# A change to a kernel

A Trainium2 kernel in raw Bass. Each change is traced through the code before it is run; then its result is given, and at the end why.

## The inputs

From the reference program:

~~~python
kernel_name = 'mk_hybrid_d1_jaxref_r4_208a9e'
~~~

The reference program's inputs, by name, type and shape:

~~~text
L0_attn_a_x: float32 [4, 2048, 256]
L0_attn_a_w_qkv: float32 [256, 768]
L0_attn_a_w_proj: float32 [256, 256]
L0_attn_a_b_proj: float32 [256]
L0_attn_b_Wq: float32 [256, 256]
L0_attn_b_Wk: float32 [256, 256]
L0_attn_b_Wv: float32 [256, 256]
L0_attn_b_Wo: float32 [256, 256]
L0_ffn_CB: float32 [256, 256]
L0_ffn_SCB: float32 [256]
L0_ffn_bias: float32 [256]
~~~

## The kernel

This version passes the check below. Parts that the changes do not touch are left out, as marked.

~~~python
from contextlib import ExitStack, contextmanager
import numpy as np
import concourse.bass as bass
from concourse import mybir
F32 = mybir.dt.float32
BF16 = mybir.dt.bfloat16
ALU = mybir.AluOpType
ACT = mybir.ActivationFunctionType
AX = mybir.AxisListType.X
P = 128
B, S, C = 4, 2048, 256
H, D = 16, 16
HG = 4
NG = H // HG
STEPS = B * NG
KC = C // P
QG = 4
GW = S // QG
TG = GW // P
NT = S // P
WIN = 32
WQ = 64
# ... lines 23 to 28 stand in the diff
NEG = -1e30
LOWEST = -3e38
EPS = 1e-5
BUFS = 3
LOOPS = (STEPS - 1) // BUFS
Q_BLOCKS = [(0, 2, 0), (0, 2, 2), (2, 1, 4), (0, 1, 5)]
K_BLOCKS = [(0, 1, 0), (0, 1, 1), (1, 1, 2), (1, 1, 3), (0, 1, 4), (2, 1, 5)]
ROW_LOADS = len(Q_BLOCKS) + len(K_BLOCKS)
# ... lines 37 to 45 stand in the diff
    causal_q[:, GW - P:] = causal_kq.T
    kk = np.arange(P + 2 * WIN)[None, :]
    qq = np.arange(P)[:, None]
    mid = (kk - qq >= 0) & (kk - qq <= 2 * WIN)
    first, last = mid & (kk >= WIN), mid & (kk < P + WIN)
# ... lines 51 to 54 left out
    mid = (k - qq >= 0) & (k - qq <= 2 * WIN)
    first, last = mid & (k >= WIN), mid & (k < P - WIN)
# ... lines 57 to 60 left out
    idx = np.arange(S, dtype=f)
    scale = (f(1.0) / (np.power(f(10000.0), np.arange(0, D, 2, dtype=f) / f(D)) + np.finfo(f).eps)).astype(f)
# ... lines 63 to 69 stand in the diff
    def __init__(self, nc, ctx, first_sem, tag):
        self.nc, self.ctx, self.first_sem, self.tag, self.sems = nc, ctx, first_sem, tag, []
    def sb(self, name, shape, dt=F32):
        return self.ctx.enter_context(self.nc.sbuf_tensor(f"{self.tag}_{name}", shape, dt))
    def ps(self, name, shape):
        return self.ctx.enter_context(self.nc.psum_tensor(f"{self.tag}_{name}", shape, F32))
    def sem(self, name):
        s = self.ctx.enter_context(self.nc.semaphore(f"{self.tag}_{name}", num=self.first_sem + len(self.sems)))
        self.sems.append(s)
        return s
# ... lines 80 to 84 left out
def setup_phase(nc, dram, con, w):
    with ExitStack() as ctx:
# ... lines 87 to 90 left out
        turned = [m.ps(f"turned{k}", [P, 512]) for k in range(KC)]
        with nc.Block() as block:
# ... lines 93 to 112 left out
                dve.tensor_copy(w["ident_b"][:], w["ident"][:]).then_inc(done, 1)
                for k in range(KC):
                    dve.wait_ge(cb_turned, k + 1)
                    dve.tensor_copy(w["ffn"][:, k, :], turned[k][:, 0:C]).then_inc(done, 1)
            @block.tensor
            def _(pe):
                pe.wait_ge(loaded, 16 * 11)
                pe.wait_ge(cb_scaled, KC)
                for k in range(KC):
                    for n in range(KC):
                        last = pe.transpose(turned[k][:, n * P:(n + 1) * P], cb[:, n, k * P:(k + 1) * P], w["ident"][:])
# ... lines 124 to 130 stand in the diff
        X = m.sb("X", [P, NT, C])
        stats = m.sb("stats", [P, TG, 6])
# ... lines 133 to 136 left out
        xn = m.sb("xn", [P, 2, TG, C])
        t_bank = [m.ps(f"t_bank{k}", [P, GW]) for k in range(KC)]
        y_bank = [m.ps(f"y_bank{k}", [P, 2, C]) for k in range(2)]
        x_in = [m.sem(f"x_in{g}") for g in range(QG)]
        x_out = m.sem("x_out")
        consts_in, power_set = m.sem("consts_in"), m.sem("power_set")
        stats_done, mv_done, var_done, rstd_done = (m.sem(n) for n in ("stats_done", "mv_done", "var_done", "rstd_done"))
# ... lines 144 to 164 stand in the diff
                pos_sb = m.sb("pos", [P, S])
            if windows:
                v_pairs = [[(WQ * u, u) for u in (2 * p, 2 * p + 1)] for p in range(NW // 2)]
                ready = lambda g: [p for p in range(NW // 2) if min(QG - 1, (WQ * (2 * p + 1) + P - PAD - 1) // GW) == g]
# ... lines 169 to 190 left out
        def slots():
            for t in range(QG + len(stages) - 1):
                for n in reversed(range(len(stages))):
                    if 0 <= t - n < QG:
# ... lines 195 to 201 stand in the diff
                n += per.get(s, 0)
                if (s, gg) == (stage, g):
                    return n
        def biased_by(stage, g):
# ... lines 206 to 211 stand in the diff
                with nc.Block() as block:
                    yield b, block
                m.barrier_and_clear()
        with batches() as (b, block):
            @block.sync
            def _(sp):
                x_src, x_dst = src(b), dst(b) if dst else None
# ... lines 219 to 226 stand in the diff
                    if stage in ("project", "ffn"):
                        n_y += 2
                    if dst and stage == last_add:
                        sp.wait_ge(y_added, n_y)
                        sp.dma_start(x_dst[:, g * TG:(g + 1) * TG, :], X[:, g * TG:(g + 1) * TG, :]).then_inc(x_out, 16)
                        n_out += 1
                    if stage == "qkv":
                        for which in range(2):
                            for oc in range(2):
                                sp.wait_ge(low_done, n_qk + 1)
                                sp.wait_ge(mid_done, n_qk + 1)
                                sp.wait_ge(hi_done, n_qk + 1)
# ... lines 239 to 245 stand in the diff
                            for i, (_, u) in enumerate(v_pairs[p]):
                                sp.dma_start(scr["v"][b, :, :, u, :].rearrange("h p c -> p h c"),
                                             v_rows[:, n_v % 2, i].rearrange("p (g j) c -> p g (j c)", g=NG)
                                             ).then_inc(v_out[n_v % 2], 16)
                            n_v += 1
# ... lines 251 to 258 stand in the diff
                n_norm = n_y = n_qk = 0
                for stage, g in slots():
                    tiles = range(g * TG, (g + 1) * TG)
# ... lines 262 to 272 left out
                    if stage in norms:
# ... lines 274 to 277 left out
                        if n_norm:
                            dve.wait_ge(rstd_done, n_norm)
                        for i, t in enumerate(tiles):
                            dve.bn_stats(stats[:, i, :], X[:, t, :]).then_inc(stats_done, 1)
                        dve.wait_ge(stats_done, TG * (n_norm + 1))
                        for i in range(TG):
                            dve.bn_aggr(mv[:, i, :], stats[:, i, :]).then_inc(mv_done, 1)
# ... lines 285 to 319 stand in the diff
            def _(pool):
                n_norm = 0
# ... lines 322 to 328 left out
                for stage, g in slots():
                    if stage in norms:
# ... lines 331 to 337 left out
                        if stage == "norm_f":
                            pool.wait_ge(xn_done, TG * n_norm)
                            for t in range(g * TG, (g + 1) * TG):
                                last = pool.tensor_tensor(X[:, t, :], X[:, t, :], w["b_ffn"][:], ALU.add)
                            last.then_inc(biased, 1)
                    if stage == "qkv":
# ... lines 344 to 362 stand in the diff
                            else:
                                out = xT_q[:, k, PAD + g * GW:PAD + (g + 1) * GW]
                            act.activation(out, t_bank[k][:], ACT.Copy).then_inc(turned_out, 1)
                            n_turn += 1
# ... lines 367 to 378 stand in the diff
                            if n_v >= 2:
                                act.wait_ge(v_out[n_v % 2], 32 * (n_v // 2))
                            act.activation(v_rows[:, n_v % 2, :, :, 0:D],
                                           v_bank[n_v % 2][:].rearrange("p u (h d) -> p u h d", h=H),
                                           ACT.Copy).then_inc(v_copied, 1)
                            n_v += 1
# ... lines 385 to 394 stand in the diff
                            values(p)
            @block.tensor
            def _(pe):
                n_norm = n_turn = n_y = n_qk = n_v = 0
                def rows_product(n, lhs, weights):
                    for i in range(2):
                        for k in range(KC):
                            last = pe.matmul(y_bank[n % 2][:, i, :], lhs(i, k), weights[:, k, :],
                                             start=(k == 0), stop=(k == KC - 1))
# ... lines 404 to 415 stand in the diff
                        for i in range(2):
                            if n_y >= 2:
                                pe.wait_ge(y_added, n_y - 1)
# ... lines 419 to 435 stand in the diff
                            nonlocal n_v
                            if n_v >= 2:
                                pe.wait_ge(v_copied, n_v - 1)
# ... lines 439 to 445 left out
                        for i in range(4):
                            if n_qk >= 2:
                                pe.wait_ge(f_done, n_qk - 1)
                            for k in range(KC):
                                last = pe.matmul(qk_bank[n_qk % 2][:], w[w_qkv][:, k, i * P:(i + 1) * P],
                                                 xT_q[:, k, PAD + g * GW:PAD + (g + 1) * GW],
# ... lines 452 to 458 stand in the diff
def attention_phase(nc, con, w, scr, tag, windows, score_scale):
    KW = P + 2 * WIN
# ... lines 461 to 465 left out
    U = len(units)
    last_unit = {g: max(u for u in range(U) if units[u][0] == g) for g in range(QG)}
# ... lines 468 to 475 left out
    jobs_at = [[i for i in range(len(jobs)) if unit_of[i] == u] for u in range(U)]
    group_jobs = [sum(1 for x in jobs if x[0] <= g) for g in range(QG)]
    max_end = [unit_of[group_jobs[g] - 1] for g in range(QG)]
    with ExitStack() as ctx:
        m = Memory(nc, ctx, w["first_sem"], tag)
        QA = m.sb("QA", [P, BUFS, HG, SP_], BF16)
        KA = m.sb("KA", [P, BUFS, HG, SP_], BF16)
        VT = NW if windows else NT
# ... lines 484 to 497 stand in the diff
            mask_q = m.sb("mask_q", [P, 3, 2 * KW], BF16)
        else:
            mask_f = m.sb("mask_f", [P, P])
            mask_k = m.sb("mask_k", [P, P], BF16)
            mask_q = m.sb("mask_q", [P, GW])
            junk = m.sb("junk", [P, 2, GW], BF16)
        s_bank = m.ps("s_bank", [P, 2, 2, GW])
        m_bank = [m.ps(f"m_bank{i}", [P, GW]) for i in range(2)]
        o_bank = m.ps("o_bank", [P, GW])
        x_bank = m.ps("x_bank", [P, GW])
        setup, set_in = m.sem("setup"), m.sem("set_in")
        qk_in = [m.sem(f"qk_in{k}") for k in range(BUFS)]
        v_in = [m.sem(f"v_in{k}") for k in range(BUFS)]
        low_kept = m.sem("low_kept")
        low_in = [[m.sem(f"low_in{k}{g}") for g in range(QG)] for k in range(BUFS)]
        out_done = [m.sem(f"out_done{i}") for i in range(2)]
        s_done, exp_done, pv_done = m.sem("s_done"), m.sem("exp_done"), m.sem("pv_done")
# ... lines 515 to 521 stand in the diff
                    src = scr["qk"][which].rearrange("o h p d s -> (o h) (p d) s")
                    src = src[bass.ds(step * HG, HG), first * D:(first + n) * D, :]
                    sp.dma_start(dst[row * D:(row + n) * D, buf, :, PAD:PAD + S],
                                 src.rearrange("j r s -> r j s")).then_inc(arrived, 16)
        def load_v(sp, step, buf, arrived):
            src = scr["v"].rearrange("b g p u c -> (b g) p u c")[bass.ds(step, 1)]
            sp.dma_start(V[:, buf].rearrange("p u j c -> p (u j c)"),
                         src.rearrange("o p u c -> (o p) (u c)")).then_inc(arrived, 16)
# ... lines 530 to 554 stand in the diff
                dve.memset(o_bank[:], 0.0).then_inc(setup, 1)
                dve.wait_ge(setup, 4)
            @block.gpsimd
            def _(pool):
                for X in (QA, KA):
                    pool.memset(X[:, :, :, 0:PAD], 0.0).then_inc(low_done, 1)
# ... lines 561 to 565 left out
        def part_of_program(steps, loads, block, exp=True, first_max=0):
            K = len(steps)
# ... lines 568 to 586 left out
            def _(sp):
                n_low = n_out = 0
                for k in range(K):
# ... lines 590 to 595 left out
                    for u in range(U + 2):
                        for g in range(QG):
                            if has_max[k] and max_end[g] + 1 == u:
# ... lines 599 to 603 left out
                                sp.dma_start(QA[ROWS:ROWS + PARTS, max_buf[k], :, PAD + g * GW:PAD + (g + 1) * GW],
                                             kept).then_inc(low_in[k][g], 16)
# ... lines 606 to 616 stand in the diff
                        sp.wait_ge(qk_in[k], 16 * ROW_LOADS)
                        sp.wait_ge(v_in[k], 16)
                    if has_max[k]:
                        for g in range(QG):
# ... lines 621 to 660 stand in the diff
                    buf = exp_buf[k]
                    pe.wait_ge(exp_done, 2 * n_pv + 2)
# ... lines 663 to 679 left out
                def maxima(k, i):
                    nonlocal n_job
                    g, j, t, c, n = jobs[i]
                    buf = max_buf[k]
                    if n_job >= 2:
                        pe.wait_ge(m_free, n_job - 1)
                    bank = m_bank[n_job % 2]
                    q_tile = lambda t: QA[0:ROWS, buf, j, PAD + t * P:PAD + (t + 1) * P]
                    if windows:
                        v = 0 if t == 0 else 2 if t == QT - 2 else 1
                        pe.matmul(bank[:, 0:n], w["ident_b"][:], mask_q[:, v, :], start=True, stop=False)
                        for x in range(2):
                            last = pe.matmul(bank[:, x * KW:(x + 1) * KW], q_tile(t + x),
                                             KA[0:ROWS, buf, j, (t + x) * P:(t + x) * P + KW], start=False, stop=(x == 1))
                    else:
                        last = pe.matmul(bank[:, 0:n], q_tile(t), KA[0:ROWS, buf, j, PAD + c * GW:PAD + c * GW + n],
                                         start=True, stop=True)
                    last.then_inc(m_done, 1)
                    n_job += 1
# ... lines 699 to 724 stand in the diff
                                pe.transpose(x_bank[0:HG * TG, 0:P], top[:, g].rearrange("p j t -> p (j t)"),
                                             w["ident"][:]).then_inc(top_turned, 1)
            @block.scalar
            def _(act):
                n_half = n_pv = 0
                for k in range(K):
                    for u in range(U + 2):
                        if exp and u < U:
                            off = units[u][3]
                            for half in range(2):
# ... lines 735 to 737 left out
                                act.activation(probs[:, n_pv % 2, 2 * half:2 * half + 2, off:GW],
                                               s_bank[:, n_half % 2, :, off:GW], ACT.Exp,
                                               scale=score_scale).then_inc(exp_done, 1)
                                n_half += 1
                            n_pv += 1
                        for g in range(QG):
                            if exp and last_unit[g] + 1 == u:
# ... lines 745 to 752 stand in the diff
                                act.wait_ge(top_turned, n + 1)
                                if n >= 1:
                                    act.wait_ge(split_2, n)
                                act.activation(low[:], x_bank[0:HG * TG, 0:P], ACT.Copy, scale=-1.0).then_inc(low_done, 1)
            @block.vector
            def _(dve):
                n_job = 0
                for k in range(K):
                    for u in range(U + 3):
                        if has_max[k] and u < U:
                            for i in jobs_at[u]:
# ... lines 764 to 778 left out
                                if group_jobs[g] == i + 1:
                                    dve.wait_ge(m_free, n_job)
                                    if k:
                                        dve.wait_ge(top_turned, (k - 1) * QG + g + 1)
                                    dve.tensor_reduce(top[:, g], part[:, :, g * TG:(g + 1) * TG, :], AX,
                                                      ALU.max).then_inc(top_done, 1)
# ... lines 785 to 794 stand in the diff
                    for u in range(U + 2):
                        for g in range(QG):
                            n = k * QG + g
                            if has_max[k] and max_end[g] + 1 == u:
                                half = low_parts[:, n % 2]
                                pool.wait_ge(low_done, n + 1)
                                if n >= 2:
                                    pool.wait_ge(low_kept, 16 * (n - 1))
                                pool.tensor_copy(half[:, 0, :], low[:]).then_inc(split_1, 1)
                                pool.wait_ge(split_1, n + 1)
                                pool.tensor_tensor(rest[:], low[:], half[:, 0, :], ALU.subtract).then_inc(split_2, 1)
                                pool.wait_ge(split_2, n + 1)
                                pool.tensor_copy(half[:, 1, :], rest[:]).then_inc(split_3, 1)
# ... lines 808 to 820 stand in the diff
                for n in range(2):
# ... lines 822 to 839 left out
def program(nc, dram, con, out):
    with ExitStack() as ctx:
        def sb(name, shape, dt=F32):
            return ctx.enter_context(nc.sbuf_tensor(name, shape, dt))
        with nc.semaphore("lowest_free") as lowest:
            first_sem = lowest.num
        w = {"first_sem": first_sem, "qkv_a": sb("qkv_a", [P, KC, 3 * C]), "qkv_b": sb("qkv_b", [P, KC, 3 * C]),
             "proj_a": sb("proj_a", [P, KC, C]), "proj_b": sb("proj_b", [P, KC, C]), "ffn": sb("ffn", [P, KC, C]),
             "b_proj": sb("b_proj", [P, C]), "b_ffn": sb("b_ffn", [P, C]),
             "ident": sb("ident", [P, P]), "ident_b": sb("ident_b", [P, P], BF16)}
        x2 = nc.dram_tensor("x2", (B, S, C), F32, kind="Internal").ap()
        qk = [nc.dram_tensor(n, (B * 2, H // 2, PARTS, D, S), BF16, kind="Internal").ap() for n in ("q_parts", "k_parts")]
# ... lines 852 to 862 stand in the diff
        attention_phase(nc, con, w, {"qk": qk, "v": v_w, "attn": attn, "low": low}, "window", True, D ** -0.5)
# ... lines 864 to 870 left out
def kernel(**inputs):
# ... lines 872 to 876 left out
    arrays, dram, con = {}, {}, {}
    for short, name in _INS.items():
        a = _np.ascontiguousarray(inputs[name])
        arrays[f"in_{short}"] = a
        dram[short] = nc.dram_tensor(f"in_{short}", a.shape, _mybir.dt.from_np(a.dtype), kind="ExternalInput").ap()
    for name, a in constants().items():
        arrays[f"const_{name}"] = a
        con[name] = nc.dram_tensor(f"const_{name}", a.shape, _mybir.dt.from_np(a.dtype), kind="ExternalInput").ap()
# ... lines 885 to 888 left out
~~~

## The check

Each version is built for the chip and then run in the instruction-level simulator with its race detector on. The run must end, and the outputs must be finite and agree with the reference within bounds. A version can fail by a data race, a semaphore race, a deadlock, NaN or inf, wrong values, a read of memory that it has not written, or a refusal by the build. The simulator fills memory that was never written with NaN and refuses most reads of bytes that still belong to an earlier tile.

## Change 1, to the kernel above

~~~diff
--- before.py
+++ after.py
@@ -23,6 +23,7 @@
 NW = S // WQ
 PAD = WIN
 SP_ = S + 2 * PAD
+RING = 4
 PARTS = 3
 ROWS = 6 * D
 VW = D + 1
@@ -37,9 +38,6 @@
 def constants():
     f = np.float32
     ident = np.eye(P, dtype=f)
-    spread = np.zeros((P, P), f)
-    for j in range(HG):
-        spread[32 * j + D, 32 * j:32 * j + 32] = 1.0
     k, q = np.arange(P)[:, None], np.arange(P)[None, :]
     causal_kq = np.where(k > q, NEG, 0.0).astype(f)
     causal_q = np.zeros((P, GW), f)
@@ -63,7 +61,7 @@
     ang = (idx[:, None] * scale[None, :]).astype(f)
     pos = np.stack([np.sin(ang), np.cos(ang)], -1).reshape(S, D).astype(f)
     pos_t = np.ascontiguousarray(np.tile(pos.T, (P // D, 1)))
-    return {"ident": ident, "spread": spread, "causal_kq": causal_kq, "causal_q": causal_q,
+    return {"ident": ident, "causal_kq": causal_kq, "causal_q": causal_q,
             "win_q": np.ascontiguousarray(win_q.reshape(P, -1)), "win_k": np.ascontiguousarray(win_k.reshape(P, -1)),
             "pos_t": pos_t}
 class Memory:
@@ -124,7 +122,7 @@
                     last.then_inc(cb_turned, 1)
         m.barrier_and_clear()
 def token_phase(nc, dram, con, w, scr, tag, src, dst, attn_in, w_proj, b_proj, has_ffn, w_qkv, pos, windows):
-    stages = (["project"] if w_proj is not None else []) + (["norm_f", "ffn"] if has_ffn else []) + (
+    stages = (["turn_a", "project"] if w_proj is not None else []) + (["norm_f", "ffn"] if has_ffn else []) + (
         ["norm_q", "qkv"] if w_qkv is not None else [])
     with ExitStack() as ctx:
         m = Memory(nc, ctx, w["first_sem"], tag)
@@ -144,21 +142,22 @@
         xn_done, turned, turned_out = m.sem("xn_done"), m.sem("turned"), m.sem("turned_out")
         y_done, y_added, biased = m.sem("y_done"), m.sem("y_added"), m.sem("biased")
         if w_proj is not None:
-            at = m.sb("at", [P, KC, S])
+            at = m.sb("at", [P, NT, C])
+            xT_a = m.sb("xT_a", [P, KC, GW])
             at_in = [m.sem(f"at_in{g}") for g in range(QG)]
         if has_ffn:
             xT_f = m.sb("xT_f", [P, KC, GW])
         if w_qkv is not None:
             xT_q = m.sb("xT_q", [P, KC, SP_])
-            F = m.sb("F", [P, 2, GW])
-            R = m.sb("R", [P, 2, GW])
-            parts = m.sb("parts", [P, 2, PARTS, GW], BF16)
+            F = m.sb("F", [P, RING, GW])
+            R = m.sb("R", [P, RING, GW])
+            parts = m.sb("parts", [P, RING, PARTS, GW], BF16)
             v_rows = m.sb("v_rows", [P, 2, 2, H, VW])
             qk_bank = [m.ps(f"qk_bank{k}", [P, GW]) for k in range(2)]
             v_bank = [m.ps(f"v_bank{k}", [P, 2, C]) for k in range(2)]
             qk_done, f_done, hi_done, rest_done, mid_done, low_done = (
                 m.sem(n) for n in ("qk_done", "f_done", "hi_done", "rest_done", "mid_done", "low_done"))
-            parts_out = [m.sem(f"parts_out{i}") for i in range(2)]
+            parts_out = [m.sem(f"parts_out{i}") for i in range(RING)]
             v_done, v_copied = m.sem("v_done"), m.sem("v_copied")
             v_out = [m.sem(f"v_out{i}") for i in range(2)]
             if pos:
@@ -195,7 +194,7 @@
                         yield stages[n], t - n
         norms = [s for s in stages if s.startswith("norm")]
         Y = {"project": 2, "ffn": 2}
-        TURN = {"norm_f": KC, "norm_q": KC}
+        TURN = {"turn_a": KC, "norm_f": KC, "norm_q": KC}
         def upto(per, stage, g):
             n = 0
             for s, gg in slots():
@@ -206,6 +205,7 @@
             if stage == "project":
                 return g + 1
             return (QG if b_proj is not None else 0) + upto({"norm_f": 1}, "norm_f", g)
+        norm_turned = [upto(TURN, stage, g) for stage, g in slots() if stage in norms]
         @contextmanager
         def batches():
             with nc.Fori(0, B) as b:
@@ -219,8 +219,9 @@
                 for g in range(QG):
                     sp.dma_start(X[:, g * TG:(g + 1) * TG, :], x_src[:, g * TG:(g + 1) * TG, :]).then_inc(x_in[g], 16)
                     if w_proj is not None:
-                        sp.dma_start(at[:, :, g * GW:(g + 1) * GW],
-                                     attn_in(b)[:, :, g * GW:(g + 1) * GW]).then_inc(at_in[g], 16)
+                        for h in range(NG):
+                            sp.dma_start(at[:, g * TG:(g + 1) * TG, h * HG * D:(h + 1) * HG * D],
+                                         attn_in(b, h)[:, g * TG:(g + 1) * TG, :]).then_inc(at_in[g], 16)
                 n_qk = n_v = n_y = n_out = 0
                 last_add = "ffn" if has_ffn else "project"
                 for stage, g in slots():
@@ -239,7 +240,7 @@
                                 for part in range(PARTS):
                                     sp.dma_start(
                                         scr["qk"][which][b * 2 + oc, :, part, :, g * GW:(g + 1) * GW],
-                                        parts[:, n_qk % 2, part, :]).then_inc(parts_out[n_qk % 2], 16)
+                                        parts[:, n_qk % RING, part, :]).then_inc(parts_out[n_qk % RING], 16)
                                 n_qk += 1
                         for p in ready(g):
                             sp.wait_ge(v_copied, n_v + 1)
@@ -251,8 +252,9 @@
                 if n_out:
                     sp.wait_ge(x_out, 16 * n_out)
                 if n_qk:
+                    for i in range(RING):
+                        sp.wait_ge(parts_out[i], 16 * PARTS * (n_qk // RING))
                     for i in range(2):
-                        sp.wait_ge(parts_out[i], 16 * PARTS * (n_qk // 2))
                         sp.wait_ge(v_out[i], 32 * (n_v // 2))
             @block.vector
             def _(dve):
@@ -285,35 +287,36 @@
                         dve.wait_ge(rstd_done, n_norm + 1)
                         dve.wait_ge(mv_done, TG * (n_norm + 1))
                         if n_norm >= 2:
-                            dve.wait_ge(turned, KC * (n_norm - 1))
+                            dve.wait_ge(turned, norm_turned[n_norm - 2])
                         for i, t in enumerate(tiles):
                             dve.tensor_scalar(xn[:, n_norm % 2, i, :], X[:, t, :], mv[:, i, 0:1], rstd[:, i:i + 1],
                                               ALU.subtract, ALU.mult).then_inc(xn_done, 1)
                         n_norm += 1
                         dve.wait_ge(xn_done, TG * n_norm)
                     if stage == "qkv":
-                        def full(n, i):
+                        def full(n):
                             dve.wait_ge(qk_done, n + 1)
-                            if n >= 2:
-                                dve.wait_ge(hi_done, n - 1)
-                                dve.wait_ge(rest_done, n - 1)
+                            if n >= RING:
+                                dve.wait_ge(hi_done, n - RING + 1)
+                                dve.wait_ge(rest_done, n - RING + 1)
                             if pos:
-                                dve.tensor_tensor(F[:, n % 2, :], qk_bank[n % 2][:], pos_sb[:, g * GW:(g + 1) * GW],
+                                dve.tensor_tensor(F[:, n % RING, :], qk_bank[n % 2][:], pos_sb[:, g * GW:(g + 1) * GW],
                                                   ALU.add).then_inc(f_done, 1)
                             else:
-                                dve.tensor_copy(F[:, n % 2, :], qk_bank[n % 2][:]).then_inc(f_done, 1)
+                                dve.tensor_copy(F[:, n % RING, :], qk_bank[n % 2][:]).then_inc(f_done, 1)
                         def rest(n):
                             dve.wait_ge(f_done, n + 1)
                             dve.wait_ge(hi_done, n + 1)
-                            if n >= 2:
-                                dve.wait_ge(mid_done, n - 1)
-                                dve.wait_ge(low_done, n - 1)
-                            dve.tensor_tensor(R[:, n % 2, :], F[:, n % 2, :], parts[:, n % 2, 0, :],
+                            if n >= RING:
+                                dve.wait_ge(mid_done, n - RING + 1)
+                                dve.wait_ge(low_done, n - RING + 1)
+                            dve.tensor_tensor(R[:, n % RING, :], F[:, n % RING, :], parts[:, n % RING, 0, :],
                                               ALU.subtract).then_inc(rest_done, 1)
                         for i in range(4):
-                            full(n_qk + i, i)
-                            if i >= 1:
-                                rest(n_qk + i - 1)
+                            full(n_qk + i)
+                            if i >= 2:
+                                rest(n_qk + i - 2)
+                        rest(n_qk + 2)
                         rest(n_qk + 3)
                         n_qk += 4
             @block.gpsimd
@@ -344,19 +347,23 @@
                         for i in range(4):
                             pool.wait_ge(rest_done, n_qk + 1)
                             pool.wait_ge(mid_done, n_qk + 1)
-                            if n_qk >= 2:
-                                pool.wait_ge(parts_out[n_qk % 2], 16 * PARTS * (n_qk // 2))
-                            pool.tensor_tensor(parts[:, n_qk % 2, 2, :], R[:, n_qk % 2, :], parts[:, n_qk % 2, 1, :],
+                            if n_qk >= RING:
+                                pool.wait_ge(parts_out[n_qk % RING], 16 * PARTS * (n_qk // RING))
+                            pool.tensor_tensor(parts[:, n_qk % RING, 2, :], R[:, n_qk % RING, :], parts[:, n_qk % RING, 1, :],
                                                ALU.subtract).then_inc(low_done, 1)
                             n_qk += 1
             @block.scalar
             def _(act):
                 n_turn = n_qk = n_v = 0
                 for stage, g in slots():
-                    if stage in norms:
+                    if stage in TURN:
                         for k in range(KC):
                             act.wait_ge(turned, n_turn + 1)
-                            if stage == "norm_f":
+                            if stage == "turn_a":
+                                if g >= 1:
+                                    act.wait_ge(y_done, upto(Y, "project", g - 1))
+                                out = xT_a[:, k, :]
+                            elif stage == "norm_f":
                                 if g >= 1:
                                     act.wait_ge(y_done, upto(Y, "ffn", g - 1))
                                 out = xT_f[:, k, :]
@@ -367,12 +374,12 @@
                     if stage == "qkv":
                         def hi(n):
                             act.wait_ge(f_done, n + 1)
-                            if n >= 2:
-                                act.wait_ge(parts_out[n % 2], 16 * PARTS * (n // 2))
-                            act.activation(parts[:, n % 2, 0, :], F[:, n % 2, :], ACT.Copy).then_inc(hi_done, 1)
+                            if n >= RING:
+                                act.wait_ge(parts_out[n % RING], 16 * PARTS * (n // RING))
+                            act.activation(parts[:, n % RING, 0, :], F[:, n % RING, :], ACT.Copy).then_inc(hi_done, 1)
                         def mid(n):
                             act.wait_ge(rest_done, n + 1)
-                            act.activation(parts[:, n % 2, 1, :], R[:, n % 2, :], ACT.Copy).then_inc(mid_done, 1)
+                            act.activation(parts[:, n % RING, 1, :], R[:, n % RING, :], ACT.Copy).then_inc(mid_done, 1)
                         def values(p):
                             nonlocal n_v
                             act.wait_ge(v_done, n_v + 1)
@@ -385,10 +392,11 @@
                         todo = list(ready(g))
                         for i in range(4):
                             hi(n_qk + i)
-                            if i >= 1:
-                                mid(n_qk + i - 1)
-                            elif todo:
+                            if i >= 2:
+                                mid(n_qk + i - 2)
+                            if todo:
                                 values(todo.pop(0))
+                        mid(n_qk + 2)
                         mid(n_qk + 3)
                         n_qk += 4
                         for p in todo:
@@ -404,12 +412,12 @@
                     last.then_inc(y_done, 1)
                 for stage, g in slots():
                     if stage == "project":
-                        pe.wait_ge(at_in[g], 16)
+                        pe.wait_ge(turned_out, upto(TURN, "turn_a", g))
                         for i in range(2):
                             if n_y >= 2:
                                 pe.wait_ge(y_added, n_y - 1)
-                            c0 = g * GW + 2 * i * P
-                            rows_product(n_y, lambda t, k: at[:, k, c0 + t * P:c0 + (t + 1) * P], w[w_proj])
+                            c0 = 2 * i * P
+                            rows_product(n_y, lambda t, k: xT_a[:, k, c0 + t * P:c0 + (t + 1) * P], w[w_proj])
                             n_y += 1
                     if stage == "ffn":
                         pe.wait_ge(turned_out, upto(TURN, "norm_f", g))
@@ -419,17 +427,23 @@
                             c0 = 2 * i * P
                             rows_product(n_y, lambda t, k: xT_f[:, k, c0 + t * P:c0 + (t + 1) * P], w["ffn"])
                             n_y += 1
-                    if stage in norms:
-                        pe.wait_ge(xn_done, TG * (n_norm + 1))
+                    if stage in TURN:
+                        if stage == "turn_a":
+                            pe.wait_ge(at_in[g], 16 * NG)
+                        else:
+                            pe.wait_ge(xn_done, TG * (n_norm + 1))
                         for k in range(KC):
-                            if n_norm:
+                            if n_turn >= KC:
                                 pe.wait_ge(turned_out, n_turn - KC + 1)
                             for i in range(TG):
-                                last = pe.transpose(t_bank[k][:, i * P:(i + 1) * P],
-                                                    xn[:, n_norm % 2, i, k * P:(k + 1) * P], w["ident"][:])
+                                if stage == "turn_a":
+                                    rows = at[:, g * TG + i, k * P:(k + 1) * P]
+                                else:
+                                    rows = xn[:, n_norm % 2, i, k * P:(k + 1) * P]
+                                last = pe.transpose(t_bank[k][:, i * P:(i + 1) * P], rows, w["ident"][:])
                             last.then_inc(turned, 1)
                             n_turn += 1
-                        n_norm += 1
+                        n_norm += stage != "turn_a"
                     if stage == "qkv":
                         pe.wait_ge(turned_out, upto(TURN, "norm_q", g))
                         def values(p):
@@ -452,7 +466,7 @@
                                                  start=(k == 0), stop=(k == KC - 1))
                             last.then_inc(qk_done, 1)
                             n_qk += 1
-                            if i == 0 and todo:
+                            if todo:
                                 values(todo.pop(0))
                         for p in todo:
                             values(p)
@@ -484,14 +498,13 @@
         V = m.sb("V", [P, BUFS, VT, HG, VW])
         probs = m.sb("probs", [P, 2, HG, GW])
         o_sb = m.sb("o_sb", [P, 2, GW])
-        inv = m.sb("inv", [P, GW])
-        o_norm = m.sb("o_norm", [P, 2, GW])
+        inv = m.sb("inv", [P, TG, HG])
+        o_norm = m.sb("o_norm", [P, 2, TG, HG, D])
         part = m.sb("part", [P, HG, QT, QG])
         top = m.sb("top", [P, QG, HG, TG])
         low = m.sb("low", [HG * TG, P])
         rest = m.sb("rest", [HG * TG, P])
         low_parts = m.sb("low_parts", [HG * TG, 2, PARTS, P], BF16)
-        spread = m.sb("spread", [P, P])
         if windows:
             mask_f = m.sb("mask_f", [P, 3 * GW])
             mask_k = m.sb("mask_k", [P, 3, GW], BF16)
@@ -515,7 +528,7 @@
         m_done, m_free, part_done, top_done = m.sem("m_done"), m.sem("m_free"), m.sem("part_done"), m.sem("top_done")
         top_turned, low_done, split_1, split_2, split_3, split_4 = (
             m.sem(n) for n in ("top_turned", "low_done", "split_1", "split_2", "split_3", "split_4"))
-        o_copied, sum_spread, inv_done, norm_done = (m.sem(n) for n in ("o_copied", "sum_spread", "inv_done", "norm_done"))
+        o_copied, o_turned, inv_done, norm_done = (m.sem(n) for n in ("o_copied", "o_turned", "inv_done", "norm_done"))
         def load(sp, step, buf, arrived):
             for blocks, dst, which in ((Q_BLOCKS, QA, 0), (K_BLOCKS, KA, 1)):
                 for first, n, row in blocks:
@@ -530,25 +543,24 @@
         with nc.Block() as block:
             @block.sync
             def _(sp):
-                sp.dma_start(spread[:], con["spread"]).then_inc(set_in, 16)
                 if windows:
                     sp.dma_start(mask_f[:, 0:3 * GW], con["win_k"]).then_inc(set_in, 16)
                     sp.wait_ge(setup, 1)
                     sp.dma_start(mask_f[:, 0:6 * KW], con["win_q"]).then_inc(set_in, 16)
-                    sp.wait_ge(set_in, 48)
+                    sp.wait_ge(set_in, 32)
                 else:
                     sp.dma_start(mask_f[:], con["causal_kq"]).then_inc(set_in, 16)
                     sp.dma_start(mask_q[:], con["causal_q"]).then_inc(set_in, 16)
-                    sp.wait_ge(set_in, 48)
+                    sp.wait_ge(set_in, 32)
             @block.vector
             def _(dve):
                 if windows:
+                    dve.wait_ge(set_in, 16)
+                    dve.tensor_copy(mask_k[:].rearrange("p a n -> p (a n)"), mask_f[:]).then_inc(setup, 1)
                     dve.wait_ge(set_in, 32)
-                    dve.tensor_copy(mask_k[:].rearrange("p a n -> p (a n)"), mask_f[:]).then_inc(setup, 1)
-                    dve.wait_ge(set_in, 48)
                     dve.tensor_copy(mask_q[:].rearrange("p a n -> p (a n)"), mask_f[:, 0:6 * KW]).then_inc(setup, 1)
                 else:
-                    dve.wait_ge(set_in, 48)
+                    dve.wait_ge(set_in, 32)
                     dve.tensor_copy(mask_k[:], mask_f[:]).then_inc(setup, 1)
                     dve.memset(junk[:], 0.0).then_inc(setup, 1)
                 dve.memset(part[:], LOWEST).then_inc(setup, 1)
@@ -606,11 +618,10 @@
                                 n_low += 1
                             if exp and last_unit[g] + 2 == u:
                                 sp.wait_ge(norm_done, n_out + 1)
-                                for j in range(HG):
-                                    dst = scr["attn"].rearrange("b (g j d) s -> (b g) j d s", g=NG, j=HG)
-                                    dst = dst[bass.ds(steps[k], 1), j, :, g * GW:(g + 1) * GW]
-                                    sp.dma_start(dst.rearrange("o d s -> (o d) s"),
-                                                 o_norm[32 * j:32 * j + D, n_out % 2, :]).then_inc(out_done[n_out % 2], 16)
+                                dst = scr["attn"][bass.ds(steps[k], 1), :, g * TG:(g + 1) * TG, :]
+                                sp.dma_start(dst.rearrange("o p t c -> (o p) (t c)"),
+                                             o_norm[:, n_out % 2].rearrange("p t j d -> p (t j d)")
+                                             ).then_inc(out_done[n_out % 2], 16)
                                 n_out += 1
                 for k in range(K):
                     if loads[k] is not None:
@@ -621,40 +632,39 @@
                             sp.wait_ge(low_in[k][g], 16)
                 if exp:
                     for i in range(2):
-                        sp.wait_ge(out_done[i], 16 * HG * (n_out // 2))
+                        sp.wait_ge(out_done[i], 16 * (n_out // 2))
             @block.tensor
             def _(pe):
                 n_job = n_half = n_pv = 0
-                def scores(k, u):
+                def scores(k, u, half):
                     nonlocal n_half
                     g, kb, _, off = units[u]
                     buf = exp_buf[k]
-                    if k and u == last_unit.get(g - 1, -1) + 1:
+                    if half == 0 and k and u == last_unit.get(g - 1, -1) + 1:
                         pe.wait_ge(low_in[k - 1][g], 16)
-                    for half in range(2):
-                        if n_half >= 2:
-                            pe.wait_ge(exp_done, n_half - 1)
-                        for i in range(2):
-                            j = 2 * half + i
-                            bank = s_bank[:, n_half % 2, i, :]
-                            if windows:
-                                v = 0 if g == 0 else 2 if g == QG - 1 else 1
-                                pe.matmul(bank, w["ident_b"][:], mask_k[:, v, :], start=True, stop=False)
-                                for n in range(GW // WQ):
-                                    q0 = g * GW + n * WQ
-                                    last = pe.matmul(bank[:, n * WQ:(n + 1) * WQ], KA[0:ROWS + PARTS, buf, j, q0:q0 + P],
-                                                     QA[0:ROWS + PARTS, buf, j, PAD + q0:PAD + q0 + WQ],
-                                                     start=False, stop=(n == GW // WQ - 1))
-                            else:
-                                diag = kb >= TG * g
-                                last = pe.matmul(bank[:, off:GW], KA[0:ROWS + PARTS, buf, j, PAD + kb * P:PAD + (kb + 1) * P],
-                                                 QA[0:ROWS + PARTS, buf, j, PAD + g * GW + off:PAD + (g + 1) * GW],
-                                                 start=True, stop=not diag)
-                                if diag:
-                                    last = pe.matmul(bank[:, off:off + P], w["ident_b"][:], mask_k[:],
-                                                     start=False, stop=True)
-                        last.then_inc(s_done, 1)
-                        n_half += 1
+                    if n_half >= 2:
+                        pe.wait_ge(exp_done, n_half - 1)
+                    for i in range(2):
+                        j = 2 * half + i
+                        bank = s_bank[:, n_half % 2, i, :]
+                        if windows:
+                            v = 0 if g == 0 else 2 if g == QG - 1 else 1
+                            pe.matmul(bank, w["ident_b"][:], mask_k[:, v, :], start=True, stop=False)
+                            for n in range(GW // WQ):
+                                q0 = g * GW + n * WQ
+                                last = pe.matmul(bank[:, n * WQ:(n + 1) * WQ], KA[0:ROWS + PARTS, buf, j, q0:q0 + P],
+                                                 QA[0:ROWS + PARTS, buf, j, PAD + q0:PAD + q0 + WQ],
+                                                 start=False, stop=(n == GW // WQ - 1))
+                        else:
+                            diag = kb >= TG * g
+                            last = pe.matmul(bank[:, off:GW], KA[0:ROWS + PARTS, buf, j, PAD + kb * P:PAD + (kb + 1) * P],
+                                             QA[0:ROWS + PARTS, buf, j, PAD + g * GW + off:PAD + (g + 1) * GW],
+                                             start=True, stop=not diag)
+                            if diag:
+                                last = pe.matmul(bank[:, off:off + P], w["ident_b"][:], mask_k[:],
+                                                 start=False, stop=True)
+                    last.then_inc(s_done, 1)
+                    n_half += 1
                 def values(k, u):
                     nonlocal n_pv
                     g, kb, _, off = units[u]
@@ -699,26 +709,35 @@
                 def take_x_bank(k, u, kind, g):
                     sums, tops, before = uses_before(k, u, kind, g)
                     if before == "sum":
-                        pe.wait_ge(inv_done, sums)
+                        pe.wait_ge(norm_done, sums)
                     if before == "top":
                         pe.wait_ge(low_done, tops)
                 for k in range(K):
                     if has_max[k] and exp and k:
                         pe.wait_ge(qk_in[k - 1], 16 * ROW_LOADS)
                     for u in range(U + 2):
+                        todo = jobs_at[u] if has_max[k] and u < U else []
+                        quarter = len(todo) // 4
                         if exp and u < U:
-                            scores(k, u)
-                        if has_max[k] and u < U:
-                            for i in jobs_at[u]:
-                                maxima(k, i)
+                            scores(k, u, 0)
+                        for i in todo[:quarter]:
+                            maxima(k, i)
+                        if exp and u < U:
+                            scores(k, u, 1)
+                        for i in todo[quarter:2 * quarter]:
+                            maxima(k, i)
                         if exp and 1 <= u <= U:
                             values(k, u - 1)
+                        for i in todo[2 * quarter:]:
+                            maxima(k, i)
                         for g in range(QG):
                             if exp and last_unit[g] + 2 == u:
                                 take_x_bank(k, u, "sum", g)
                                 pe.wait_ge(o_copied, k * QG + g + 1)
-                                pe.matmul(x_bank[:], spread[:], o_sb[:, (k * QG + g) % 2, :], start=True,
-                                          stop=True).then_inc(sum_spread, 1)
+                                for t in range(TG):
+                                    last = pe.transpose(x_bank[:, t * P:(t + 1) * P],
+                                                        o_sb[:, (k * QG + g) % 2, t * P:(t + 1) * P], w["ident"][:])
+                                last.then_inc(o_turned, 1)
                             if has_max[k] and max_end[g] + 1 == u:
                                 take_x_bank(k, u, "top", g)
                                 pe.wait_ge(top_done, k * QG + g + 1)
@@ -745,8 +764,7 @@
                                 n = k * QG + g
                                 act.wait_ge(pv_done, k * U + last_unit[g] + 1)
                                 if n >= 2:
-                                    act.wait_ge(sum_spread, n - 1)
-                                    act.wait_ge(norm_done, n - 1)
+                                    act.wait_ge(o_turned, n - 1)
                                 act.activation(o_sb[:, n % 2, :], o_bank[:], ACT.Copy).then_inc(o_copied, 1)
                             if has_max[k] and max_end[g] + 1 == u:
                                 n = k * QG + g
@@ -785,10 +803,15 @@
                         for g in range(QG):
                             if exp and last_unit[g] + 2 == u:
                                 n = k * QG + g
-                                dve.wait_ge(sum_spread, n + 1)
-                                if n >= 1:
-                                    dve.wait_ge(norm_done, n)
-                                dve.reciprocal(inv[:], x_bank[:]).then_inc(inv_done, 1)
+                                rows = x_bank[:].rearrange("p (t j r) -> p t j r", t=TG, j=HG)
+                                dve.wait_ge(o_turned, n + 1)
+                                dve.reciprocal(inv[:], rows[:, :, :, D]).then_inc(inv_done, 1)
+                                dve.wait_ge(inv_done, n + 1)
+                                if n >= 2:
+                                    dve.wait_ge(out_done[n % 2], 16 * (n // 2))
+                                dve.tensor_tensor(o_norm[:, n % 2], rows[:, :, :, 0:D],
+                                                  inv[:].unsqueeze(3).broadcast_to([P, TG, HG, D]),
+                                                  ALU.mult).then_inc(norm_done, 1)
             @block.gpsimd
             def _(pool):
                 for k in range(K):
@@ -808,13 +831,6 @@
                                 pool.wait_ge(split_3, n + 1)
                                 pool.tensor_tensor(half[:, 2, :], rest[:], half[:, 1, :],
                                                    ALU.subtract).then_inc(split_4, 1)
-                            if exp and last_unit[g] + 2 == u:
-                                pool.wait_ge(inv_done, n + 1)
-                                pool.wait_ge(o_copied, n + 1)
-                                if n >= 2:
-                                    pool.wait_ge(out_done[n % 2], 16 * HG * (n // 2))
-                                pool.tensor_tensor(o_norm[:, n % 2, :], o_sb[:, n % 2, :], inv[:],
-                                                   ALU.mult).then_inc(norm_done, 1)
         with nc.Block() as block:
             @block.sync
             def _(sp):
@@ -852,11 +868,11 @@
         v_w = nc.dram_tensor("v_w", (B, NG, P, NW, HG * VW), F32, kind="Internal").ap()
         v_t = nc.dram_tensor("v_t", (B, NG, P, NT, HG * VW), F32, kind="Internal").ap()
         low = nc.dram_tensor("low_maxima", (BUFS * QG, PARTS, HG, GW), BF16, kind="Internal").ap()
-        attn = nc.dram_tensor("attn", (B, C, S), F32, kind="Internal").ap()
+        attn = nc.dram_tensor("attn", (STEPS, P, NT, HG * D), F32, kind="Internal").ap()
         def rows(x):
             return lambda b: x[bass.ds(b, 1)].rearrange("o (t p) c -> p (o t) c", p=P)
-        def attn_in(b):
-            return attn[bass.ds(b, 1)].rearrange("o (k p) s -> p (o k) s", p=P)
+        def attn_in(b, h):
+            return attn[bass.ds(b * NG + h, 1)].rearrange("h p t c -> (h p) t c")
         setup_phase(nc, dram, con, w)
         token_phase(nc, dram, con, w, {"qk": qk, "v": v_w}, "first", rows(dram["x"]), None, None, None, None, False,
                     "qkv_a", False, True)
~~~

### Trace

1. The hunks in the order of the diff.
 - `RING = 4` is new; the `spread` constant goes.
 - `stages` gains `"turn_a"`. `at` becomes `[P, NT, C]`, and `xT_a` is new.
 - `F`, `R` and `parts` go to `RING` slots, and `parts_out` to four semaphores.
 - `TURN` gains `turn_a`; `norm_turned` is new.
 - Sync queue: four loads of `at` per group, `parts` by `% RING`, and new final waits.
 - Vector: `full`/`rest` use `RING`, and `rest` lags by two.
 - GpSimd: low part by `% RING`.
 - Scalar: `turn_a` copy into `xT_a`; `hi`/`mid` use `RING`, `mid` lags by two, and `values` may run on every `i`.
 - Tensor: `project` reads `xT_a`, there are `turn_a` transposes, and `values` runs after every `i`.
 - Attention: `inv` and `o_norm` change shape, `o_turned` replaces `sum_spread`, and the `set_in` totals drop. `scores` is split by half and the maxima are interleaved. x_bank takes four transposes, and the normalisation moves from GpSimd to Vector.
 - `attn` becomes `(STEPS, P, NT, HG * D)`.

2. Space in the token phase. `F` and `R` grow 4 KiB each, `parts` 6 KiB, and `xT_a` adds 4 KiB; `at` stays at 16 KiB. The printed large buffers are: weights about 21, `X` 16, `xn` 8, `at` 16, `xT_a` 4, `xT_f` 4, `xT_q` 16.5, `F` 8, `R` 8, `parts` 12, `v_rows` 4.25, `pos` 8, about 126 KiB. The Trainium skill's SBUF page gives about 208 KiB usable. PSUM stays at eight banks in both phases. This closes.

3. `attn` layout. Token s = t*128 + p. The transpose puts the token's p on partitions and 32*j + r on columns, so `rows[:, :, :, 0:D]` holds head j, dim d. The store writes step b*NG + h, and the load puts it in columns h*64 to h*64+63. Channel = h*64 + j*16 + d, the former `(g j d)` order. `at_in[g]` gets four DMAs of 16, and the wait is `16 * NG` = 64. This closes.

4. Does the `TURN` count still protect `t_bank` and `xn`? The wait `turned_out >= n_turn - KC + 1` covers the previous use of the same bank, because each `TURN` stage uses both banks in turn. `norm_turned[n_norm - 2]` is the inclusive count of `turned` up to the norm that last used that `xn` slot. `xT_a` for g is written after `upto(Y, "project", g - 1)`, and project(g-1) sits earlier in slot order. These close.

5. Rings of four. `full(4)` waits `hi_done` 1 and `rest_done` 1; `rest(4)` waits `mid_done` 1 and `low_done` 1. `hi(4)` waits `parts_out[0]` for 16*3*1 = 48, the three DMAs of entry 0. `n_qk` ends at 16, so the final wait is 48*4 on each. Counts agree.

6. Order of Vector against Scalar for q/k entries. Vector: full0, full1, full2, rest0, full3, rest1, rest2, rest3. Scalar: hi0, hi1, hi2, mid0, hi3, mid1, mid2, mid3. Leaving the v work aside, each `rest(i)` needs `hi(i)`, earlier on Scalar, and each `mid(i)` needs `rest(i)`, earlier on Vector than anything that waits for it. This part closes.

7. The v work inserted in that order. The first phase is called with `windows` True. `v_pairs` has NW//2 = 16 entries, and `ready(g)` takes p with `min(QG - 1, (WQ * (2 * p + 1) + P - PAD - 1) // GW) == g`, where the quotient is (128p + 159)//512. For g = 0: p=0 gives 159, p=1 gives 287, p=2 gives 415, p=3 gives 543. So `ready(0)` = [0, 1, 2], three pairs.
 Scalar in group 0 now runs:
 - i=0: hi(0), `if todo: values(todo.pop(0))` runs v0;
 - i=1: hi(1), then v1;
 - i=2: hi(2), mid(0), then v2;
 - i=3: hi(3), mid(1); then mid(2), mid(3).

8. Can v2 start? At `n_v` = 2 the code has `if n_v >= 2: act.wait_ge(v_out[n_v % 2], 32 * (n_v // 2))`, so `v_out[0] >= 32`. Only the sync queue raises it, with the two DMAs of pair 0, `.then_inc(v_out[n_v % 2], 16)`. They stand under `for p in ready(g)`, which follows the whole `for which` / `for oc` loop of the same group.

9. When does the sync queue leave that loop? It waits `low_done`, `mid_done` and `hi_done` for n_qk + 1 at n_qk = 0, 1, 2, 3. When Scalar stands at v2, it has issued hi0, hi1, hi2 and mid0. So `hi_done` reaches at most 3 and `mid_done` at most 1. The sync queue passes n_qk = 0 and stops at n_qk = 1, which needs `mid_done` 2. mid(1) is behind v2 on Scalar. The DMAs of pair 0 are therefore never issued, and `v_out[0]` stays 0. Scalar waits on sync, and sync waits on Scalar.

10. Could something else break the cycle? Scalar's queue is strict FIFO by the Trainium skill's TensorE page, so mid(1) cannot pass a blocked v2. The semaphores start at zero for the batch: a leftover count would need a missing clear, and this is the first phase's first batch. On the tensor side v2 is reachable: its wait is `v_copied >= 1`, met by v0. It is the slot `v_rows[:, 0]` that is held. The former order had v0 only at i = 0, the mids through 3, and v1 and v2 after them, so v2's wait came behind mid(3) and was met. The cycle comes from the new `if todo:` on each trip.

11. Attention, briefly. `norm_done` replaces `inv_done` in `take_x_bank` and follows both Vector reads of x_bank. `inv` is rewritten only after `o_turned` n+1, which follows `norm_done` n through that wait, directly or through an intervening top use. `o_norm` waits `out_done[n % 2] >= 16 * (n // 2)`, matching one DMA per group. The `todo` slices cover all jobs. The product has one PSUM input and one SBUF input, which Vector may take. Nothing is found there.

12. Weighing. The cycle of steps 7 to 9 lies in the first token phase, first batch, group 0, with no dependence on timing. No race or wrong value was found before it. Forecast: the kernel stops with Scalar waiting on `v_out[0]` and the sync queue waiting on `mid_done`, a deadlock.

Verdict before the run: it deadlocks (chance of passing: 3 in 100).

### Result

The version deadlocked.

~~~text
DeadlockException: Deadlock detected!
simulate(): machine quiescent with 14 timeline(s) still parked — deadlock:
  Core 0: ACT waits for SP, SP waits for PL, PL waits for ACT.
  The program has branches, so an instruction said to be still to come may never run.
  Core 0: ACT is stuck at I-865 (Activation, kernel.py:388): first_v_out0 (Sem129) is 0 and must be >= 32. SP I-240 (DMACopy, kernel.py:248) would add 16, but comes 16 instructions after I-205, where SP is stuck; 15 more instructions would add to it.
  Core 0
~~~

## Trying a fix

Steps 7 to 9 found it: ACT at I-865 is v2, with first_v_out0 at 0 against 32; SP's I-240 is pair 0's store, behind I-205. PL enters because SP waits `low_done` before `mid_done`. The message is cut after "Core 0".

~~~diff
--- before.py
+++ after.py
@@ -395,5 +395,5 @@
                             if i >= 2:
                                 mid(n_qk + i - 2)
-                            if todo:
+                            if todo and i < 2:
                                 values(todo.pop(0))
                         mid(n_qk + 2)
~~~

Each group's first two pairs reuse `v_rows` slots stored in earlier groups; later pairs now follow `mid(n_qk + 3)`, so sync can reach the stores they need. The tensor queue's fourth pair needs only the group's second copy, made at i = 1. Its `if todo:` can stay. Counts and space are unchanged. The remaining risk is a second fault in the attention phase, which this run did not reach. Chance of passing: 88 in 100.

The patched version passed the check.

The run confirms the cure: with `if todo and i < 2:` the version passes, so no second fault shows; it was not run on a chip. The patch gives up a third or fourth early Scalar copy within a group. More `v_rows` slots with matching `v_out` semaphores would be another place to mend. The forecast's "Each group's first two pairs reuse `v_rows` slots stored in earlier groups" is false for group 0, which has no earlier group in its batch: with `n_v` below 2, its first two pairs wait for no store.

## Why change 1 failed

The deciding rule comes from the code: each queue issues its waits in order, so a copy that waits for a store must not stand ahead of work that this store's queue needs first. Before the change, the third and later copies of a group came after its last mid. A chip would hang too, as the TensorE page calls Scalar's queue strict FIFO (not run).

The trace in hindsight. The forecast of a deadlock was right, and steps 7 to 9 decided it.

One detail is false. Step 9 says the sync queue "stops at n_qk = 1, which needs `mid_done` 2", and step 12 has "the sync queue waiting on `mid_done`". The first wait of that entry is `sp.wait_ge(low_done, n_qk + 1)`, so it stops at `low_done` 2, on GpSimd. Step 9's "Scalar waits on sync, and sync waits on Scalar" leaves GpSimd out of the ring.

The failing run did not test the attention findings of step 11. The patched version passed with the attention lines unchanged, which agrees with them.

To carry over. When a copy that waits for a buffer's store is moved earlier on one engine's queue, list what the storing queue must pass before that store, and check that none of it needs work now queued behind the copy.
